# A change to a kernel

A Trainium2 kernel in raw Bass. Each change is traced through the code before it is run; then its result is given, and at the end why.

## The inputs

The reference program's inputs, by name, type and shape:

~~~text
L0_attn_x: float32 [16, 256, 128]
L0_attn_w_qkv: float32 [128, 384]
L0_attn_w_out: float32 [128, 128]
L0_attn_b_out: float32 [128]
L0_attn_proj: float32 [16, 8, 32]
L0_ffn_router_w: float32 [8, 128]
L0_ffn_router_b: float32 [8]
L0_ffn_temperature: float32 [1]
L0_ffn_wg: float32 [8, 128, 256]
L0_ffn_wp: float32 [8, 128, 256]
L0_ffn_wo: float32 [8, 256, 128]
~~~

## The kernel

This version passes the check below. Parts that the changes do not touch are left out, as marked.

~~~python
from contextlib import ExitStack
import concourse.bass as bass
from concourse import mybir
F32 = mybir.dt.float32
F32R = mybir.dt.float32r
I32 = mybir.dt.int32
ALU = mybir.AluOpType
ACT = mybir.ActivationFunctionType
AX_X = mybir.AxisListType.X
P = 128
LN_EPS = 1e-5
DEN_EPS = 1e-6
# ... lines 13 to 16 left out
def build_program(nc, x, wqT, wkT, wv, w_out, b_out, proj, router_wT, router_b, temperature, w_expert, out):
    D = wv.shape[0]
    NT = x.shape[1] // D
    NB = NT // 2
    HEADS, F = 16, proj.shape[1]
    HD = D // HEADS
    E = router_wT.shape[1]
    FF = w_expert.shape[2] // 3
    FC = FF // P
    FEAT = HEADS * F
    CH = FEAT // P
    HC = HEADS // CH
    VC = HC * HD
    AUG = VC + HC
    TOPK = 2
    ST = 256
    SLOT_TILES = (NT * P * TOPK - E) // ST + E
    LOOP = 6
    GROUP = 4
    NG = NT // GROUP
# ... lines 37 to 45 stand in the diff
    USED = D + 2
    SPARE = SLOT_TILES * ST
    TOKENS = NT * P
    slots_x = nc.dram_tensor("slots_x", [SLOT_TILES * ST, DX], F32, kind="Internal").ap()
    rows_y = nc.dram_tensor("rows_y", [SLOT_TILES * ST + TOPK * TOKENS, D], F32, kind="Internal").ap()
    with ExitStack() as ctx:
        def sb(name, shape, dt=F32):
            return ctx.enter_context(nc.sbuf_tensor(name, shape, dt))
        def sem(name):
            return ctx.enter_context(nc.semaphore(name))
# ... lines 56 to 60 left out
        chunk_mask = sb("chunk_mask", [P, AUG])
        rank_of_expert = sb("rank_of_expert", [P, E])
        tile_number = sb("tile_number", [P, SLOT_TILES, E])
# ... lines 64 to 74 stand in the diff
        proj_diag = sb("proj_diag", [P, HEADS, F])
        w_feat_high, w_feat_low = (sb(n, [P, 2, FEAT], F32R) for n in ("w_feat_high", "w_feat_low"))
        xnT_high, xnT_low = (sb(n, [P, NT * P], F32R) for n in ("xnT_high", "xnT_low"))
        router_sb = sb("router_sb", [P, E])
        router_b_sb = sb("router_b_sb", [P, E])
        temp_sb = sb("temp_sb", [P, 1])
        temp_lim = sb("temp_lim", [P, 1])
        inv_temp = sb("inv_temp", [P, 1])
        stats = sb("stats", [P, NT, 6])
        moments = sb("moments", [P, NT, 2])
# ... lines 85 to 91 stand in the diff
        kv_sb = [sb(f"kv_sb{i}", [P, CH, AUG]) for i in range(2)]
        qT_sb = [sb(f"qT_sb{h}", [P, CH * P]) for h in range(2)]
        den = sb("den", [P, 2 * CH, HC])
        inv_den = sb("inv_den", [P, 2 * CH, HC])
        att = sb("att", [P, 2 * P])
        attT = sb("attT", [P, 2 * P])
        W = NT * E
# ... lines 99 to 111 left out
        prefix, start = (sb(n, [P, E, NT]) for n in ("prefix", "start"))
        position, picked = sb("position", [P, W]), [sb(f"picked{k}", [P, W]) for k in range(TOPK)]
        padded_i, whole_i = sb("padded_i", [P, E], I32), sb("whole_i", [P, E], I32)
        end_slot, first_slot = (sb(n, [P, E]) for n in ("end_slot", "first_slot"))
        slot_f = [sb(f"slot_f{k}", [P, NT]) for k in range(TOPK)]
        slot_i = [sb(f"slot_i{k}", [P, NT], I32) for k in range(TOPK)]
        past = sb("past", [P, SLOT_TILES, E])
# ... lines 119 to 124 stand in the diff
        xT_high = [sb(f"xT_high{i}", [P, ST], F32R) for i in range(2)]
        xT_low = [sb(f"xT_low{i}", [P, ST], F32R) for i in range(2)]
        gate_act = [sb(f"gate_act{i}", [P, FC * ST]) for i in range(2)]
        hidden = [sb(f"hidden{i}", [P, FC, ST]) for i in range(2)]
        row_i = sb("row_i", [P, SLOT_TILES, 2], I32)
        bank = [ctx.enter_context(nc.psum_tensor(f"bank{i}", [P, 512], F32)) for i in range(8)]
        V_BANK, Z_BANK, QT_BANK, KV_BANK, ROUTE_BANK = 0, 1, 5, 6, 7
        ND = CH * AUG
        x_landed = [sem(f"x_landed{g}") for g in range(NG)]
        feature_weights_landed, weights_landed, zeros_landed = (
            sem(n) for n in ("feature_weights_landed", "weights_landed", "zeros_landed"))
        zeros_set, consts_set, ident_set, chunk_mask_set = (
            sem(n) for n in ("zeros_set", "consts_set", "ident_set", "chunk_mask_set"))
        head_set, proj_landed = sem("head_set"), sem("proj_landed")
        stats_done, moments_done, std_done, rstd_done, shift_done = (
            sem(n) for n in ("stats_done", "moments_done", "std_done", "rstd_done", "shift_done"))
        xn_by_pool, xn_by_act = sem("xn_by_pool"), sem("xn_by_act")
        xnT_ready, xnT_copied, scores_ready, base_added = (
            sem(n) for n in ("xnT_ready", "xnT_copied", "scores_ready", "base_added"))
        diag_ready, w_feat_ready, w_feat_copied = sem("diag_ready"), sem("w_feat_ready"), sem("w_feat_copied")
# ... lines 145 to 151 stand in the diff
            sem(n) for n in ("attT_ready", "attT_copied", "proj_ready", "acc_added"))
        route_step = sem("route_step")
        row_shifted, row_exped, row_summed, row_lned, row_normed = (
            sem(n) for n in ("row_shifted", "row_exped", "row_summed", "row_lned", "row_normed"))
        cols_in, col_maxed, col_summed, col_lned, col_normed, rows_in = (
            sem(n) for n in ("cols_in", "col_maxed", "col_summed", "col_lned", "col_normed", "rows_in"))
        gates_summed = sem("gates_summed")
        gate_half, gate_quarter = sb("gate_half", [P, W // 2]), sb("gate_quarter", [P, W // 4])
        gates_exped, mask_ready, counts_ready, slots_ready, experts_ready = (
            sem(n) for n in ("gates_exped", "mask_ready", "counts_ready", "slots_ready", "experts_ready"))
        scattered = [sem(f"scattered{i}") for i in range(FLIGHT)]
        w_landed = [sem(f"w_landed{i}") for i in range(LOOP)]
        rows_landed = [sem(f"rows_landed{i}") for i in range(LOOP)]
        y_sent = [sem(f"y_sent{i}") for i in range(YR)]
        meta_set, weights_set, bias_added = sem("meta_set"), sem("weights_set"), sem("bias_added")
        w_high_ready, w_low_ready, xT_high_ready, xT_low_ready = (
            sem(n) for n in ("w_high_ready", "w_low_ready", "xT_high_ready", "xT_low_ready"))
        xT_ready, up_ready, relu_done, hidden_ready, y_ready, y_copied = (
            sem(n) for n in ("xT_ready", "up_ready", "relu_done", "hidden_ready", "y_ready", "y_copied"))
        plane_landed = [[sem(f"plane{k}_landed{g}") for g in range(NG)] for k in range(TOPK)]
        added_by_pool, added_by_dve = sem("added_by_pool"), sem("added_by_dve")
        out_stored = sem("out_stored")
        N_FEATURE_WEIGHTS, N_WEIGHTS = 3, 5
        def routing_tile(j):
            return (j % 2) * NB + j // 2
        def by_tile(t):
            return t[:, :].rearrange("p (i e) -> p i e", e=E)
        def by_expert(t):
            return t[:, :].rearrange("p (e i) -> p i e", e=E)
        def wide(t, n):
# ... lines 182 to 195 stand in the diff
                step(b, b // 2, b % 2, front=b + 1 < NB, back=b < NB)
        def ahead(n, q, r):
# ... lines 198 to 200 left out
        def y_plane(k, g):
            whole = (xn, w_tile)[k][:, :, :].rearrange("p j d -> p (j d)")
            return whole[:, g * GROUP * D:(g + 1) * GROUP * D]
# ... lines 204 to 207 left out
        def store_group(engine, g, added, before):
            engine.wait_ge(added, TOPK * (before + 1))
            cols = slice(g * GROUP * D, (g + 1) * GROUP * D)
            engine.dma_start(out[:, cols], acc[:, g * GROUP:(g + 1) * GROUP, :].rearrange("p j d -> p (j d)"))\
                .then_inc(out_stored, 16)
        def combine(engine, k, g, added, before):
            engine.wait_ge(plane_landed[k][g], 16)
            if k == 1:
                engine.wait_ge(added, TOPK * before + 1)
            tiles = acc[:, g * GROUP:(g + 1) * GROUP, :].rearrange("p j d -> p (j d)")
            engine.tensor_tensor(tiles, y_plane(k, g), tiles, ALU.add).then_inc(added, 1)
        def exists(k):
            return not isinstance(k, int) or k < SLOT_TILES
        def experts(engine, step):
# ... lines 222 to 224 left out
            with engine.Fori(1, last) as q:
                for r in range(LOOP):
                    step(q, r)
            for k in range(LOOP * last, SLOT_TILES):
                step(k // LOOP, k % LOOP)
        block = ctx.enter_context(nc.Block())
        @block.sync
        def _(sp):
            for g in range(NG):
                cols = slice(g * GROUP * D, (g + 1) * GROUP * D)
                sp.dma_start(acc[:, g * GROUP:(g + 1) * GROUP, :].rearrange("p j d -> p (j d)"),
                             x[:, cols]).then_inc(x_landed[g], 16)
            for dst, src in ((wv_sb[:, :], wv), (w_out_sb[:, :], w_out), (b_out_sb[:, :], b_out.broadcast_to([P, D])),
                             (router_b_sb[:, :], router_b.broadcast_to([P, E])),
                             (temp_sb[:, :], temperature.broadcast_to([P, 1]))):
                sp.dma_start(dst, src).then_inc(weights_landed, 16)
            sp.wait_ge(zeros_set, 1)
# ... lines 242 to 248 stand in the diff
                if late(k, LOOP):
                    sp.wait_ge(y_copied, k - LOOP + 1)
                sp.dma_start(x_tile[r][:, :, :],
                             xs[bass.ds(k, 1), :, :, 0:USED].rearrange("a p t d -> (a p) t d"))\
                    .then_inc(rows_landed[r], 16)
            def load_weights(k, q, r):
                sp.reg_load(expert_reg, expert_i[0:1, bass.ds(k, 1)])
                e = bass.ds(sp.snap(expert_reg, min_val=0, max_val=E - 1), 1)
                if late(k, LOOP):
                    sp.wait_ge(y_ready, k - LOOP + 1)
                sp.dma_start(w_tile[:, r, :], w_expert[e, :, :].rearrange("a p n -> (a p) n"))\
                    .then_inc(w_landed[r], 16)
            def expert_step(q, r):
                weights, rows = ahead(LOOP - 1, q, r), ahead(4, q, r)
                if exists(weights[0]) and late(weights[0], LOOP):
# ... lines 264 to 269 stand in the diff
            for i in range(FLIGHT):
                sp.wait_ge(scattered[i], 16 * NT * TOPK // FLIGHT)
            for k in range(4):
                load_rows(*ahead(k, 0, 0))
            experts(sp, expert_step)
            for n in range(YR):
                r = (SLOT_TILES + n) % YR
                sp.wait_ge(y_sent[r], 2 * 16 * len(range(r, SLOT_TILES, YR)))
            planes = rows_y[SPARE:SPARE + TOPK * TOKENS, :].rearrange("(k p j) d -> k p (j d)", k=TOPK, p=P)
            for n in range(NG // 2):
                for g in (n, NG // 2 + n):
                    for k in range(TOPK):
                        sp.dma_start(y_plane(k, g), planes[k, :, g * GROUP * D:(g + 1) * GROUP * D])\
                            .then_inc(plane_landed[k][g], 16)
            for g in range(NG // 2):
                store_group(sp, g, added_by_pool, g)
            sp.wait_ge(out_stored, 16 * NG)
        @block.gpsimd
        def _(pool):
# ... lines 289 to 292 left out
            pool.memset(eps_tile[:, :], LN_EPS).then_inc(consts_set, 1)
            pool.memset(ones[:, :], 1.0).then_inc(consts_set, 1)
# ... lines 295 to 301 stand in the diff
            pool.memset(ident[:, :], 0.0).then_inc(zeros_set, 1)
# ... lines 303 to 316 stand in the diff
            pool.iota(spare_row[:, :], pattern=[[P, 2 * SLOT_TILES]], base=0, channel_multiplier=1,
                      allow_small_or_imprecise_dtypes=True).then_inc(consts_set, 1)
            pool.memset(scan_keep[:, :, 0:1], 0.0).then_inc(consts_set, 1)
            pool.iota(rank_of_expert[:, :], pattern=[[-1, E]], base=E, channel_multiplier=0,
                      allow_small_or_imprecise_dtypes=True).then_inc(consts_set, 1)
            pool.iota(tile_number[:, :, :], pattern=[[ST, SLOT_TILES], [0, E]], base=0, channel_multiplier=0,
                      allow_small_or_imprecise_dtypes=True).then_inc(consts_set, 1)
            for g in range(NG):
                pool.wait_ge(rstd_done, g + 1)
                for t in range(GROUP - BY_ACT):
                    j = g * GROUP + t
                    ins = pool.tensor_scalar(xn[:, j, 0:D], acc[:, j, :], moments[:, j, 0:1], rstd[:, j:j + 1],
                                             ALU.subtract, ALU.mult)
                ins.then_inc(xn_by_pool, 1)
# ... lines 331 to 340 stand in the diff
                j, cols = half_tile(n)
                pool.tensor_tensor(acc[:, j, cols], acc[:, j, cols], xn[:, j, cols], ALU.add).then_inc(base_added, 1)
            def add_bias(n):
                j, cols = half_tile((n + 4 * (EARLY - 1)) % (2 * NT))
                pool.tensor_tensor(acc[:, j, cols], acc[:, j, cols], b_out_sb[:, cols], ALU.add).then_inc(bias_added, 1)
# ... lines 346 to 351 stand in the diff
                half, to = E >> (n + 1), (gate_half, gate_quarter, gate_sum)[n]
                if n >= 1:
                    pool.wait_ge(gates_summed, n)
                to = to[:, :].rearrange("p (i e) -> p i e", e=half)
                pool.tensor_tensor(to, parts[:, :, 0:half], parts[:, :, half:2 * half], ALU.add).then_inc(gates_summed, 1)
# ... lines 357 to 362 stand in the diff
                pool.wait_ge(slots_ready, k + 1)
                if k == 1:
# ... lines 365 to 369 left out
                for j in range(NT):
# ... lines 371 to 374 left out
                    pool.wait_ge(z_shifted, 4 * LOOP_FROM - LEAD + 8 * n // PER_TWO)
# ... lines 376 to 378 left out
            def send_rows(k):
                pool.wait_ge(y_copied, k + 1)
                for t in range(2):
# ... lines 382 to 384 left out
                    for piece in range(n * NT // SLOT_TILES, (n + 1) * NT // SLOT_TILES):
                        add_bias(piece)
                pool.memset(gap[:, k:k + 1], 0.0)
            pool.wait_ge(acc_added, EARLY - 1)
            for k in range(SLOT_TILES):
                send_rows(k)
            pool.wait_ge(bias_added, 2 * NT)
            pool.wait_ge(acc_added, GROUP // 2 * (NG // 2))
# ... lines 393 to 399 stand in the diff
                pe.wait_ge(diag_ready, 1)
                diag = proj_diag[:, :, :].rearrange("p h f -> p (h f)")
                pe.matmul(bank[2][:, :], wkT_sb[:, :], diag, start=True, stop=True).then_inc(w_feat_ready, 1)
                pe.matmul(bank[3][:, :], wqT_sb[:, :], diag, start=True, stop=True).then_inc(w_feat_ready, 1)
            def keep_warm(n, free_bank):
                for _ in range(n):
                    pe.matmul(bank[free_bank][:, 0:P], ones[:, :], ones[:, :], start=True, stop=True)
            def transposes(g):
                if g >= 2:
                    pe.wait_ge(xnT_copied, g - 1)
                pe.wait_ge(xn_by_pool, g + 1)
                pe.wait_ge(xn_by_act, g + 1)
                for t in range(GROUP):
                    mm = pe.transpose(bank[g % 2][:, t * P:(t + 1) * P], xn[:, g * GROUP + t, 0:D], ident[:, :])
                mm.then_inc(xnT_ready, 1)
            def router(g):
                pe.wait_ge(xnT_copied, g + 1)
# ... lines 417 to 423 stand in the diff
            keep_warm(8, 4)
            pe.wait_ge(feature_weights_landed, 16 * N_FEATURE_WEIGHTS)
# ... lines 426 to 432 stand in the diff
            def xT(t, f, half):
                return t[:, (2 * f + half) * P:(2 * f + half + 1) * P]
            def z(n, f):
                if n == 0:
                    pe.wait_ge(xnT_split, f // 2 + 1)
                if late(f, 1):
                    pe.wait_ge(z_shifted, 4 * f + n - 3)
                to, half, qk = bank[Z_BANK + n][:, :], n % 2, n // 2
# ... lines 441 to 456 stand in the diff
                    pe.wait_ge(y_copied, SLOT_TILES)
# ... lines 458 to 464 stand in the diff
                if h == 1 and route:
                    pe.wait_ge(qT_copied, 2 * b + 1)
# ... lines 467 to 469 left out
                elif late(b, 2):
                    pe.wait_ge(acc_added, b - 1)
                for c in range(CH):
                    mm = pe.transpose(bank[qT_bank(h, route)][:, c * P:(c + 1) * P],
                                      feat[par][2 + h][:, c * P:(c + 1) * P], ident[:, :])
                mm.then_inc(qT_ready, 1)
            def numden(b, par):
                pe.wait_ge(qT_copied, 2 * b + 2)
                pe.wait_ge(kv_masked, b + 1)
                for h in range(2):
                    for c in range(CH):
                        at = ND + (h * CH + c) * AUG
                        mm = pe.matmul(bank[KV_BANK][:, at:at + AUG], qT_sb[h][:, c * P:(c + 1) * P],
                                       kv_sb[par][:, c, :], start=True, stop=True)
                mm.then_inc(nd_ready, 1)
            def attention_T(b):
                pe.wait_ge(att_ready, b + 1)
                for h in range(2):
                    mm = pe.transpose(bank[V_BANK][:, (2 + h) * P:(3 + h) * P], att[:, h * P:(h + 1) * P],
                                      ident[:, :])
                mm.then_inc(attT_ready, 1)
            def project(b, last, route):
# ... lines 492 to 494 left out
                for h in range(2):
                    mm = pe.matmul(bank[QT_BANK][:, h * P:(h + 1) * P], attT[:, h * P:(h + 1) * P],
                                   w_out_sb[:, :], start=True, stop=True)
                mm.then_inc(proj_ready, 1)
            def route_link(n):
                part = n % 5
                if n < 0:
                    router(NG - 1)
                elif n >= 5 * SINKHORN_ITERS:
                    if n == 5 * SINKHORN_ITERS + 1:
                        pe.wait_ge(mask_ready, 1)
                        pe.matmul(bank[ROUTE_BANK][:, 0:W], earlier_r[:, :], mask[:, :], start=True, stop=True)
# ... lines 507 to 520 stand in the diff
                                          col_log[:, h * P:(h + 1) * P], ident[:, :])
                    mm.then_inc(rows_in, 1)
            def step(b, b_half, par, front=True, back=True, tail=True, route=False):
                f, f_par = b + 1, 1 - par
# ... lines 525 to 527 left out
                if front:
                    z(0, f)
                elif back:
                    keep_warm(6, ROUTE_BANK)
                if route and b >= 0:
                    route_link(link - 1)
                if front:
                    z(1, f)
                if route:
# ... lines 537 to 539 left out
                    route_link(link + 3)
                    route_link(link + 4)
# ... lines 542 to 552 stand in the diff
                if not front and back:
                    keep_warm(3, ROUTE_BANK)
                if back:
                    qT(0, b, par, route)
                if front and not route:
                    z(2, f)
                if back:
                    qT(1, b, par, route)
                if route and back:
                    route_link(link + LINKS)
                if front and not route:
                    z(3, f)
                if tail:
                    project(b - 1, last=not back, route=route)
                if not front and back:
                    keep_warm(3, Z_BANK)
                if back:
                    numden(b, par)
            pe.wait_ge(xnT_copied, NG)
            pe.wait_ge(w_feat_split, 2)
            attend_early(pe, step)
            def rows_T(k, q, r):
# ... lines 575 to 577 left out
                for t in range(2):
                    mm = pe.transpose(bank[r % 2][:, t * P:(t + 1) * P], x_tile[r][:, t, 0:D], ident[:, :])
                mm.then_inc(xT_ready, 1)
            def up(k, q, r):
                par = r % 2
# ... lines 583 to 586 left out
                for half in range(2):
                    for c in range(FC):
                        cols = slice(half * FF + c * P, half * FF + (c + 1) * P)
                        to = bank[2 + 2 * half + par][:, c * ST:(c + 1) * ST]
                        pe.matmul(to, w_high[par][:, cols], xT_high[par][:, :], start=True, stop=False)
                        pe.matmul(to, w_high[par][:, cols], xT_low[par][:, :], start=False, stop=False)
                        mm = pe.matmul(to, w_low[par][:, cols], xT_high[par][:, :], start=False, stop=True)
                    mm.then_inc(up_ready, 1)
            def down(k, q, r):
                pe.wait_ge(hidden_ready, k + 1)
                if late(k, 2):
                    pe.wait_ge(y_copied, k - 1)
                for t in range(2):
                    for c in range(FC):
                        at = 2 * FF + c * D
                        mm = pe.matmul(bank[6 + r % 2][:, t * D:(t + 1) * D], hidden[r % 2][:, c, t * P:(t + 1) * P],
                                       w_tile[:, r, at:at + D], start=(c == 0), stop=(c == FC - 1))
                mm.then_inc(y_ready, 1)
            def expert_step(q, r):
                if exists(ahead(2, q, r)[0]):
                    rows_T(*ahead(2, q, r))
# ... lines 608 to 620 stand in the diff
        def _(act):
            act.preload_act_table_set(SQRT_TABLE)
# ... lines 623 to 625 left out
            act.wait_ge(consts_set, 1)
            def root(g):
                act.wait_ge(moments_done, g + 1)
                tiles = slice(g * GROUP, (g + 1) * GROUP)
                act.activation(std[:, tiles], moments[:, tiles, 1], ACT.Sqrt, bias=eps_tile[:, :])\
                    .then_inc(std_done, 1)
            def normalise(g):
                act.wait_ge(shift_done, g + 1)
                for j in range((g + 1) * GROUP - BY_ACT, (g + 1) * GROUP):
                    ins = act.activation(xn[:, j, 0:D], acc[:, j, :], ACT.Identity, bias=shift[:, j:j + 1],
                                         scale=rstd[:, j:j + 1])
# ... lines 637 to 643 stand in the diff
                if 1 <= g <= NG:
                    normalise(g - 1)
# ... lines 646 to 648 left out
            def features(n, f, par):
                act.wait_ge(z_shifted, 4 * f + n + 1)
                if late(f, 2):
                    if n < 2:
                        act.wait_ge(kv_ready, f - 1)
# ... lines 654 to 665 stand in the diff
                    act.wait_ge(nd_ready, b)
                act.copy(qT_sb[h][:, :], bank[qT_bank(h, route)][:, :]).then_inc(qT_copied, 1)
            def copy_attT(b):
                act.wait_ge(attT_ready, b + 1)
                if late(b, 1):
                    act.wait_ge(proj_ready, b)
                act.copy(attT[:, :], bank[V_BANK][:, 2 * P:4 * P]).then_inc(attT_copied, 1)
            def route_link(n):
                it, part = n // 5, n % 5
                if n == 5 * SINKHORN_ITERS:
                    act.wait_ge(rows_in, SINKHORN_ITERS)
                    act.activation(gate_exp[:, :], bank[ROUTE_BANK][:, W:2 * W], ACT.Exp).then_inc(gates_exped, 1)
                elif n < 5 * SINKHORN_ITERS:
                    if part == 0:
                        act.wait_ge(row_shifted, it + 1)
                        act.activation(row_exp[:, :], row_shift[:, :], ACT.Exp).then_inc(row_exped, 1)
# ... lines 682 to 693 stand in the diff
                def links(*slots):
                    for n in slots:
                        if route:
                            route_link(link + n)
                links(0)
                if front:
                    features(0, f, f_par)
                links(1, 2)
                if front:
                    features(1, f, f_par)
                links(3, 4)
# ... lines 705 to 724 stand in the diff
                    act.wait_ge(up_ready, 2 * k - 2)
                act.copy(xT_high[r % 2][:, :], bank[r % 2][:, 0:ST]).then_inc(xT_high_ready, 1)
# ... lines 727 to 732 stand in the diff
                    act.wait_ge(hidden_ready, k - 1)
                act.activation(gate_act[r % 2][:, :], bank[2 + r % 2][:, :], ACT.Relu).then_inc(relu_done, 1)
            def expert_step(q, r):
                if exists(ahead(2, q, r)[0]):
                    rows_high(*ahead(2, q, r))
# ... lines 738 to 745 stand in the diff
            experts(act, expert_step)
            attend_late(step)
            for n in range(NG // 2):
                store_group(act, NG // 2 + n, added_by_dve, n)
        @block.vector
        def _(dve):
            dve.memset(chunk_mask[:, :], 0.0).then_inc(chunk_mask_set, 1)
            dve.wait_ge(chunk_mask_set, 1)
            for m in range(HC):
                rows = slice(F * m, F * (m + 1))
                dve.memset(chunk_mask[rows, HD * m:HD * (m + 1)], 1.0).then_inc(chunk_mask_set, 1)
                dve.memset(chunk_mask[rows, VC + m:VC + m + 1], 1.0).then_inc(chunk_mask_set, 1)
            def statistics(g):
                dve.wait_ge(x_landed[g], 16)
                for t in range(GROUP):
                    ins = dve.bn_stats(stats[:, g * GROUP + t, :], acc[:, g * GROUP + t, :])
# ... lines 762 to 786 left out
            for n in range(2):
                dve.wait_ge(w_feat_copied, n + 1)
                dve.tensor_tensor(w_feat_low[:, n, :], bank[2 + n][:, :], w_feat_high[:, n, :].bitcast(F32),
                                  ALU.subtract).then_inc(w_feat_split, 1)
# ... lines 791 to 801 left out
            def mask_kv(b, par):
                dve.wait_ge(kv_ready, b + 1)
                if late(b, 2):
                    dve.wait_ge(nd_ready, b - 1)
                dve.tensor_tensor(kv_sb[par][:, :, :], bank[KV_BANK][:, 0:CH * AUG].rearrange("p (c a) -> p c a", c=CH),
                                  over_tiles(chunk_mask, CH), ALU.mult).then_inc(kv_masked, 1)
            nd = bank[KV_BANK][:, ND:ND + 2 * CH * AUG].rearrange("p (c a) -> p c a", a=AUG)
            def denominators(b):
                dve.wait_ge(nd_ready, b + 1)
                dve.tensor_scalar(den[:, :, :], nd[:, :, VC:AUG], DEN_EPS, None, ALU.add).then_inc(den_step, 1)
            def invert(b):
                dve.wait_ge(den_step, 2 * b + 1)
                dve.reciprocal(inv_den[:, :, :], den[:, :, :]).then_inc(den_step, 1)
            def divide(b):
                dve.wait_ge(den_step, 2 * b + 2)
                if late(b, 1):
                    dve.wait_ge(attT_ready, b)
                dve.tensor_tensor(att[:, :].rearrange("p (c m d) -> p c m d", c=2 * CH, m=HC),
                                  nd[:, :, 0:VC].rearrange("p c (m d) -> p c m d", m=HC),
                                  inv_den[:, :, :].unsqueeze(3).broadcast_to([P, 2 * CH, HC, HD]), ALU.mult)\
                    .then_inc(att_ready, 1)
            def add_projection(b):
                dve.wait_ge(proj_ready, b + 1)
                dve.wait_ge(base_added, 4 * b + 4)
                if late(b, EARLY - 1) and isinstance(b, int):
                    dve.wait_ge(bias_added, 2 * NT - 4 * (EARLY - 1))
                tiles = acc[:, bass.ds(2 * b, 2), :]
                dve.tensor_tensor(tiles, bank[QT_BANK][:, 0:2 * P].rearrange("p (t d) -> p t d", t=2), tiles, ALU.add)\
                    .then_inc(acc_added, 1)
# ... lines 831 to 841 left out
            def route_link(n):
                it, part = n // 5, n % 5
                if n < 5 * SINKHORN_ITERS:
                    if part == 0:
                        if it == 0:
                            dve.wait_ge(scores_ready, NG)
# ... lines 848 to 851 left out
                        else:
                            dve.wait_ge(rows_in, it)
# ... lines 854 to 858 left out
                    elif part == 1:
                        dve.wait_ge(row_exped, it + 1)
                        dve.tensor_reduce(row_sum[:, :], by_tile(row_exp), AX_X, ALU.add).then_inc(row_summed, 1)
                    elif part == 2:
                        dve.wait_ge(row_lned, it + 1)
                        dve.tensor_tensor(by_tile(row_log), by_tile(row_shift), wide(row_ln, E), ALU.subtract)\
                            .then_inc(row_normed, 1)
                    elif part == 3:
                        dve.wait_ge(cols_in, it + 1)
                        dve.tensor_reduce(col_negmax[:, :], bank[ROUTE_BANK][:, 0:W], AX_X, ALU.max, negate=True)\
                            .then_inc(col_maxed, 1)
                    elif part == 4:
                        dve.wait_ge(col_lned, it + 1)
                        dve.tensor_scalar(col_log[:, :], bank[ROUTE_BANK][:, 0:W], col_negmax[:, :], col_ln[:, :],
                                          ALU.add, ALU.subtract).then_inc(col_normed, 1)
# ... lines 874 to 894 left out
            def place():
# ... lines 896 to 913 left out
                dve.tensor_scalar(expert_i[:, :], expert_f[:, :], float(E - 1), None, ALU.min).then_inc(experts_ready, 1)
            def step(b, b_half, par, front=True, back=True, tail=True, route=False):
# ... lines 916 to 956 left out
                if back and route:
                    route_link(link + LINKS)
                    mask_kv(b, par)
                    route_link(link + LINKS + 1)
                if tail:
                    add_projection(b - 1)
                if front and not route:
                    z_shift(3, f)
            dve.wait_ge(chunk_mask_set, 1 + 2 * HC)
            dve.wait_ge(consts_set, CONSTS)
            dve.wait_ge(weights_landed, 16 * N_WEIGHTS)
# ... lines 968 to 977 stand in the diff
                                  ALU.subtract).then_inc(xT_low_ready, 1)
            def multiply(k, q, r):
                dve.wait_ge(relu_done, k + 1)
                dve.wait_ge(up_ready, 2 * k + 2)
                if late(k, 2):
# ... lines 983 to 985 left out
            def copy_y(k, q, r):
                dve.wait_ge(y_ready, k + 1)
                if late(k, YR):
# ... lines 989 to 994 left out
            def weights_low(k, q, r):
                dve.wait_ge(w_high_ready, k + 1)
                if late(k, 2):
# ... lines 998 to 1003 stand in the diff
                    weights_low(*ahead(2, q, r))
# ... lines 1005 to 1025 stand in the diff
    import concourse.bacc as bacc
    from concourse.bass_utils import run_bass_kernel_spmd
    x = np.asarray(L0_attn_x)
    B, T, D = x.shape
    NT = B * T // P
    w_qkv = np.asarray(L0_attn_w_qkv)
    wg, wp, wo = (np.asarray(a) for a in (L0_ffn_wg, L0_ffn_wp, L0_ffn_wo))
    E, _, FF = wg.shape
    wo_rows = wo.reshape(E, FF // P, P, D).transpose(0, 2, 1, 3).reshape(E, P, FF // P * D)
# ... lines 1035 to 1055 left out
~~~

## The check

Each version is built for the chip and then run in the instruction-level simulator with its race detector on. The run must end, and the outputs must be finite and agree with the reference within bounds. A version can fail by a data race, a semaphore race, a deadlock, NaN or inf, wrong values, a read of memory that it has not written, or a refusal by the build. The simulator fills memory that was never written with NaN and refuses most reads of bytes that still belong to an earlier tile.

## Change 1, to the kernel above

~~~diff
--- before.py
+++ after.py
@@ -37,9 +37,9 @@
     BY_ACT = 2
     LOOP_FROM = 2
     LINKS = 8
-    EARLY = 13
+    EARLY = 14
     FLIGHT = 4
-    PER_TWO = 11
+    PER_TWO = 10
     LEAD = 1
     YR = 16
     DX = D + 16
@@ -64,11 +64,10 @@
         scan_keep = sb("scan_keep", [P, E, NT])
         spare_row = sb("spare_row", [P, 2 * SLOT_TILES])
         eps_tile = sb("eps_tile", [P, 1])
-        zeros = sb("zeros", [P, 2 * DX])
         gap = sb("gap", [P, SLOT_TILES])
         acc = sb("acc", [P, NT, D])
         xn = sb("xn", [P, NT, DX])
-        xnT = sb("xnT", [P, NT * P])
+        v_aug = sb("v_aug", [P, NT, CH * AUG])
         wqT_sb, wkT_sb, wv_sb, w_out_sb = (sb(n, [P, D]) for n in ("wqT_sb", "wkT_sb", "wv_sb", "w_out_sb"))
         b_out_sb = sb("b_out_sb", [P, D])
         proj_sb = sb("proj_sb", [P, F])
@@ -85,7 +84,6 @@
         std = sb("std", [P, NT])
         rstd = sb("rstd", [P, NT])
         shift = sb("shift", [P, NT])
-        v_aug = [sb(f"v_aug{i}", [P, 2, CH, AUG]) for i in range(2)]
         neg_max = [sb(f"neg_max{n}", [P, HEADS]) for n in range(4)]
         z_sb = [sb(f"z_sb{n}", [P, FEAT]) for n in range(4)]
         feat = [[sb(f"feat{i}_{n}", [P, FEAT]) for n in range(4)] for i in range(2)]
@@ -119,6 +117,7 @@
         expert_f = sb("expert_f", [P, SLOT_TILES])
         expert_i = sb("expert_i", [P, SLOT_TILES], I32)
         w_tile = sb("w_tile", [P, LOOP, 3 * FF])
+        zeros = w_tile[:, 0, 0:2 * DX]
         x_tile = [sb(f"x_tile{i}", [P, 2, USED]) for i in range(LOOP)]
         w_high = [sb(f"w_high{i}", [P, 2 * FF], F32R) for i in range(2)]
         w_low = [sb(f"w_low{i}", [P, 2 * FF], F32R) for i in range(2)]
@@ -145,7 +144,8 @@
         w_feat_split, xnT_rounded, xnT_split = sem("w_feat_split"), sem("xnT_rounded"), sem("xnT_split")
         z_ready, z_negmax, z_shifted, feat_ready = (
             sem(n) for n in ("z_ready", "z_negmax", "z_shifted", "feat_ready"))
-        v_ready, v_copied, kv_ready, kv_masked = (sem(n) for n in ("v_ready", "v_copied", "kv_ready", "kv_masked"))
+        v_ready, v_copied, ones_set, kv_ready, kv_masked = (
+            sem(n) for n in ("v_ready", "v_copied", "ones_set", "kv_ready", "kv_masked"))
         qT_ready, qT_copied, nd_ready, den_step, att_ready = (
             sem(n) for n in ("qT_ready", "qT_copied", "nd_ready", "den_step", "att_ready"))
         attT_ready, attT_copied, proj_ready, acc_added = (
@@ -182,14 +182,26 @@
             return t[:, :].unsqueeze(2).broadcast_to([P, t.shape[1], n])
         def over_tiles(t, n):
             return t[:, :].unsqueeze(1).broadcast_to([P, n, t.shape[1]])
+        def xnT(j):
+            return v_aug[:, j, 0:P]
+        def xnT_group(g):
+            return v_aug[:, g * GROUP:(g + 1) * GROUP, 0:P]
+        def v_group(g):
+            return v_aug[:, g * GROUP:(g + 1) * GROUP, :].rearrange("p j (c a) -> p (j c) a", a=AUG)
+        def by_token_tile(t):
+            return t.rearrange("p (j d) -> p j d", d=P)
+        def v_bank(g):
+            return bank[(KV_BANK, V_BANK)[g % 2]]
         def qT_bank(h, route):
             return QT_BANK if h == 0 or route else ROUTE_BANK
         def late(v, n):
             return not isinstance(v, int) or v >= n
-        def attend_early(engine, step):
+        def attend_early(engine, step, ahead_of_last=None):
             step(-1, -1, 1, back=False, tail=False, route=True)
             step(0, 0, 0, tail=False, route=True)
             for b in range(1, EARLY):
+                if b == EARLY - 1 and ahead_of_last:
+                    ahead_of_last()
                 step(b, b // 2, b % 2)
         def attend_late(step):
             for b in range(EARLY, NB + 1):
@@ -242,7 +254,7 @@
             ZR = ST * SLOT_TILES // P
             for r in range(0, ZR, 2):
                 rows = slots_x.rearrange("(p r) d -> p (r d)", p=P)
-                sp.dma_start(rows[:, r * DX:(r + 2) * DX], zeros[:, :]).then_inc(zeros_landed, 16)
+                sp.dma_start(rows[:, r * DX:(r + 2) * DX], zeros).then_inc(zeros_landed, 16)
             expert_reg = sp.alloc_register("expert_reg")
             xs = slots_x.rearrange("(k t p) d -> k p t d", t=2, p=P)
             def load_rows(k, q, r):
@@ -264,6 +276,7 @@
                     load_weights(*weights)
                 if exists(rows[0]):
                     load_rows(*rows)
+            sp.wait_ge(zeros_landed, 16 * (ST * SLOT_TILES // P // 2))
             sp.wait_ge(experts_ready, 1)
             for k in range(LOOP):
                 load_weights(*ahead(k, 0, 0))
@@ -295,7 +308,7 @@
             pool.wait_ge(head_set, 1)
             pool.affine_select(out=head_of_row[:, :], in_=head_of_row[:, :], compare_op=ALU.is_ge, fill=0.0, base=0,
                                pattern=[[-HD, HEADS]], channel_multiplier=1).then_inc(head_set, 1)
-            pool.memset(zeros[:, :], 0.0).then_inc(zeros_set, 1)
+            pool.memset(zeros, 0.0).then_inc(zeros_set, 1)
             pool.wait_ge(head_set, 2)
             pool.affine_select(out=head_of_row[:, :], in_=head_of_row[:, :], compare_op=ALU.is_ge, fill=0.0,
                                base=HD - 1, pattern=[[HD, HEADS]], channel_multiplier=-1).then_inc(head_set, 1)
@@ -303,14 +316,12 @@
             pool.memset(xn[:, :, D:DX], 0.0).then_inc(zeros_set, 1)
             pool.memset(earlier[:, :], 1.0).then_inc(zeros_set, 1)
             pool.memset(scan_keep[:, :, :], 1.0).then_inc(zeros_set, 1)
-            for i in range(2):
-                pool.memset(v_aug[i][:, :, :, VC:AUG], 1.0).then_inc(consts_set, 1)
             pool.wait_ge(zeros_set, 5)
             pool.affine_select(out=ident[:, :], in_=ident[:, :], compare_op=ALU.not_equal, fill=1.0, base=0,
                                pattern=[[-1, P]], channel_multiplier=1).then_inc(ident_set, 1)
             pool.affine_select(out=earlier[:, :], in_=earlier[:, :], compare_op=ALU.is_ge, fill=0.0, base=-1,
                                pattern=[[1, P]], channel_multiplier=-1).then_inc(consts_set, 1)
-            pool.wait_ge(consts_set, 5)
+            pool.wait_ge(consts_set, 3)
             pool.tensor_copy(earlier_r[:, :], earlier[:, :]).then_inc(consts_set, 1)
             pool.tensor_copy(ones_r[:, :], ones[:, :]).then_inc(consts_set, 1)
             row_after(0)
@@ -331,10 +342,15 @@
             for g in range(NG):
                 cols = slice(g * GROUP * P, (g + 1) * GROUP * P)
                 pool.wait_ge(xnT_copied, g + 1)
-                pool.tensor_copy(xnT_high[:, cols], xnT[:, cols]).then_inc(xnT_rounded, 1)
+                pool.tensor_copy(by_token_tile(xnT_high[:, cols]), xnT_group(g)).then_inc(xnT_rounded, 1)
                 pool.wait_ge(xnT_rounded, g + 1)
-                pool.tensor_tensor(xnT_low[:, cols], xnT[:, cols], xnT_high[:, cols].bitcast(F32), ALU.subtract)\
+                pool.tensor_tensor(by_token_tile(xnT_low[:, cols]), xnT_group(g), by_token_tile(xnT_high[:, cols].bitcast(F32)),
+                                   ALU.subtract)\
                     .then_inc(xnT_split, 1)
+            def set_ones(g):
+                pool.wait_ge(v_ready, g + 1)
+                pool.wait_ge(xnT_split, g + 1)
+                pool.memset(v_group(g)[:, :, VC:AUG], 1.0).then_inc(ones_set, 1)
             def half_tile(n):
                 return n // 2, slice(n % 2 * D // 2, (n % 2 + 1) * D // 2)
             def add_xn(n):
@@ -346,6 +362,8 @@
             pool.wait_ge(weights_landed, 16 * N_WEIGHTS)
             pool.wait_ge(xn_by_pool, NG)
             pool.wait_ge(xn_by_act, NG)
+            for g in range(NG - 2):
+                set_ones(g)
             pool.wait_ge(gates_exped, 1)
             parts = by_tile(gate_exp)
             for n in range(3):
@@ -357,6 +375,8 @@
                 parts = to
             pool.wait_ge(gates_summed, 3)
             pool.tensor_scalar(gate_sum[:, :], gate_sum[:, :], GATE_EPS, None, ALU.add).then_inc(gates_summed, 1)
+            for g in range(NG - 2, NG):
+                set_ones(g)
             pool.wait_ge(zeros_landed, 16 * (ST * SLOT_TILES // P // 2))
             pool.wait_ge(weights_set, TOPK)
             for k in range(TOPK):
@@ -393,7 +413,7 @@
             for n in range(NG // 2):
                 for k in range(TOPK):
                     combine(pool, k, n, added_by_pool, n)
-        CONSTS = 11
+        CONSTS = 9
         @block.tensor
         def _(pe):
             def feature_weights():
@@ -417,7 +437,7 @@
                 for t in range(GROUP):
                     j = g * GROUP + t
                     i = routing_tile(j)
-                    mm = pe.matmul(bank[ROUTE_BANK][:, i * E:(i + 1) * E], xnT[:, j * P:(j + 1) * P],
+                    mm = pe.matmul(bank[ROUTE_BANK][:, i * E:(i + 1) * E], xnT(j),
                                    router_sb[:, :], start=True, stop=True)
                 mm.then_inc(scores_ready, 1)
             pe.wait_ge(consts_set, 2)
@@ -426,7 +446,7 @@
             feature_weights()
             pe.wait_ge(ident_set, 1)
             for g in range(NG):
-                keep_warm(1, 4)
+                keep_warm(2, 4)
                 transposes(g)
                 if g >= 1:
                     router(g - 1)
@@ -441,16 +461,18 @@
                 pe.matmul(to, xT(xnT_high, f, half), w_feat_high[:, qk, :], start=True, stop=False)
                 pe.matmul(to, xT(xnT_high, f, half), w_feat_low[:, qk, :], start=False, stop=False)
                 pe.matmul(to, xT(xnT_low, f, half), w_feat_high[:, qk, :], start=False, stop=True).then_inc(z_ready, 1)
-            def v(f, par):
-                if late(f, 1):
-                    pe.wait_ge(v_copied, f)
-                for h in range(2):
-                    mm = pe.matmul(bank[V_BANK][:, h * P:(h + 1) * P], xT(xnT, f, h),
-                                   wv_sb[:, :], start=True, stop=True)
+            def values(g):
+                if g == 0:
+                    pe.wait_ge(weights_landed, 16 * N_WEIGHTS)
+                if g >= 2:
+                    pe.wait_ge(v_copied, g - 1)
+                for t in range(GROUP):
+                    mm = pe.matmul(v_bank(g)[:, t * P:(t + 1) * P], xnT(g * GROUP + t), wv_sb[:, :], start=True, stop=True)
                 mm.then_inc(v_ready, 1)
             def kv(b, par):
                 pe.wait_ge(feat_ready, 4 * b + 2)
-                pe.wait_ge(v_copied, b + 1)
+                pe.wait_ge(v_copied, NG - 1 if b == 0 else NG)
+                pe.wait_ge(ones_set, b // 2 + 1)
                 if late(b, 1):
                     pe.wait_ge(att_ready, b)
                 if isinstance(b, int) and b == EARLY:
@@ -458,7 +480,7 @@
                 for c in range(CH):
                     for h in range(2):
                         mm = pe.matmul(bank[KV_BANK][:, c * AUG:(c + 1) * AUG], feat[par][h][:, c * P:(c + 1) * P],
-                                       v_aug[par][:, h, c, :], start=(h == 0), stop=(h == 1))
+                                       v_aug[:, 2 * b + h, c * AUG:(c + 1) * AUG], start=(h == 0), stop=(h == 1))
                 mm.then_inc(kv_ready, 1)
             def qT(h, b, par, route):
                 pe.wait_ge(feat_ready, 4 * b + 3 + h)
@@ -507,14 +529,14 @@
                         pe.matmul(bank[ROUTE_BANK][:, W:2 * W], ones_r[:, :], mask[:, :], start=True, stop=True)\
                             .then_inc(counts_ready, 1)
                 elif part == 2:
-                    keep_warm(3, KV_BANK)
+                    values(2 * (n // 5))
                     pe.wait_ge(row_normed, n // 5 + 1)
                     for h in range(2):
                         mm = pe.transpose(bank[ROUTE_BANK][:, h * P:(h + 1) * P], row_log[:, h * P:(h + 1) * P],
                                           ident[:, :])
                     mm.then_inc(cols_in, 1)
                 elif part == 4:
-                    keep_warm(3, KV_BANK)
+                    values(2 * (n // 5) + 1)
                     pe.wait_ge(col_normed, n // 5 + 1)
                     for h in range(2):
                         mm = pe.transpose(bank[ROUTE_BANK][:, W + h * P:W + (h + 1) * P],
@@ -542,11 +564,10 @@
                     z(3, f)
                     route_link(link + 5)
                     route_link(link + 6)
-                if front:
-                    v(f, f_par)
                 if back:
                     if route:
-                        keep_warm(12, KV_BANK)
+                        values(NG - 2)
+                        values(NG - 1)
                     kv(b, par)
                 if tail:
                     attention_T(b - 1)
@@ -608,13 +629,14 @@
                 if exists(ahead(1, q, r)[0]):
                     up(*ahead(1, q, r))
                 down(*ahead(0, q, r))
-            pe.wait_ge(v_copied, EARLY + 1)
             pe.wait_ge(z_shifted, 4 * (EARLY + 1))
             pe.wait_ge(acc_added, EARLY - 1)
-            pe.wait_ge(att_ready, EARLY)
+            keep_warm(6, 4)
             rows_T(0, 0, 0)
             rows_T(1, 0, 1)
+            keep_warm(4, 4)
             up(0, 0, 0)
+            pe.wait_ge(att_ready, EARLY)
             experts(pe, expert_step)
             attend_late(step)
         @block.scalar
@@ -637,7 +659,7 @@
                 ins.then_inc(xn_by_act, 1)
             def copy_xnT(g):
                 act.wait_ge(xnT_ready, g + 1)
-                act.copy(xnT[:, g * GROUP * P:(g + 1) * GROUP * P], bank[g % 2][:, :]).then_inc(xnT_copied, 1)
+                act.copy(xnT_group(g), by_token_tile(bank[g % 2][:, :])).then_inc(xnT_copied, 1)
             for g in range(NG + 2):
                 if g < NG:
                     root(g)
@@ -654,12 +676,10 @@
                     else:
                         act.wait_ge(qT_ready, 2 * f - 4 + n - 1)
                 act.activation(feat[par][n][:, :], z_sb[n][:, :], ACT.Exp).then_inc(feat_ready, 1)
-            def copy_v(f, par):
-                act.wait_ge(v_ready, f + 1)
-                if late(f, 2):
-                    act.wait_ge(kv_ready, f - 1)
-                act.copy(v_aug[par][:, :, :, 0:VC], bank[V_BANK][:, 0:2 * P]
-                         .rearrange("p (h c v) -> p h c v", h=2, c=CH)).then_inc(v_copied, 1)
+            def copy_values(g):
+                act.wait_ge(v_ready, g + 1)
+                act.wait_ge(xnT_split, g + 1)
+                act.copy(v_group(g)[:, :, 0:VC], v_bank(g)[:, :].rearrange("p (b v) -> p b v", v=VC)).then_inc(v_copied, 1)
             def copy_qT(h, b, route):
                 act.wait_ge(qT_ready, 2 * b + h + 1)
                 if late(b, 1):
@@ -682,12 +702,14 @@
                     elif part == 1:
                         act.wait_ge(row_summed, it + 1)
                         act.activation(row_ln[:, :], row_sum[:, :], ACT.Ln).then_inc(row_lned, 1)
+                        copy_values(2 * it)
                     elif part == 3:
                         act.wait_ge(col_maxed, it + 1)
                         act.activation(col_exp[:, :], bank[ROUTE_BANK][:, 0:W], ACT.Exp, bias=col_negmax[:, :],
                                        accum_out=col_sum[:, :]).then_inc(col_summed, 1)
                         act.wait_ge(col_summed, it + 1)
                         act.activation(col_ln[:, :], col_sum[:, :], ACT.Ln).then_inc(col_lned, 1)
+                        copy_values(2 * it + 1)
             def step(b, b_half, par, front=True, back=True, tail=True, route=False):
                 f, f_par = b + 1, 1 - par
                 link = LINKS * f if route else None
@@ -705,20 +727,19 @@
                 if route:
                     features(2, f, f_par)
                     links(5, 6, 7)
+                if back and route:
+                    copy_values(NG - 2)
+                    copy_values(NG - 1)
                 if back:
                     copy_qT(0, b, route)
                 if tail:
                     copy_attT(b - 1)
-                if route:
-                    copy_v(f, f_par)
                 if back:
                     copy_qT(1, b, route)
                 if front and not route:
-                    copy_v(f, f_par)
                     features(2, f, f_par)
                 if front:
                     features(3, f, f_par)
-            attend_early(act, step)
             def rows_high(k, q, r):
                 act.wait_ge(xT_ready, k + 1)
                 if late(k, 2):
@@ -727,6 +748,9 @@
             def weights_high(k, q, r):
                 act.wait_ge(w_landed[r], 16 * (q + 1))
                 act.copy(w_high[r % 2][:, :], w_tile[:, r, 0:2 * FF]).then_inc(w_high_ready, 1)
+            def first_weights_high():
+                for k in range(2):
+                    weights_high(k, 0, k)
             def relu(k, q, r):
                 act.wait_ge(up_ready, 2 * k + 1)
                 if late(k, 2):
@@ -738,8 +762,7 @@
                     weights_high(*ahead(2, q, r))
                 if exists(ahead(1, q, r)[0]):
                     relu(*ahead(1, q, r))
-            for k in range(2):
-                weights_high(k, 0, k)
+            attend_early(act, step, first_weights_high)
             for k in range(2):
                 rows_high(k, 0, k)
             relu(0, 0, 0)
@@ -968,10 +991,6 @@
             settle(dve.tensor_scalar(temp_lim[:, :], temp_sb[:, :], 0.1, None, ALU.max))
             settle(dve.reciprocal(inv_temp[:, :], temp_lim[:, :]))
             settle(dve.tensor_scalar(router_b_sb[:, :], router_b_sb[:, :], inv_temp[:, :], None, ALU.mult))
-            attend_early(dve, step)
-            denominators(EARLY - 1)
-            invert(EARLY - 1)
-            divide(EARLY - 1)
             def rows_low(k, q, r):
                 dve.wait_ge(xT_high_ready, k + 1)
                 dve.tensor_tensor(xT_low[r % 2][:, :], bank[r % 2][:, 0:ST], xT_high[r % 2][:, :].bitcast(F32),
@@ -998,6 +1017,9 @@
                     dve.wait_ge(up_ready, 2 * k - 2)
                 dve.tensor_tensor(w_low[r % 2][:, :], w_tile[:, r, 0:2 * FF], w_high[r % 2][:, :].bitcast(F32),
                                   ALU.subtract).then_inc(w_low_ready, 1)
+            def first_weights_low():
+                for k in range(2):
+                    weights_low(k, 0, k)
             def expert_step(q, r):
                 if exists(ahead(2, q, r)[0]):
                     rows_low(*ahead(2, q, r))
@@ -1005,21 +1027,31 @@
                 if exists(ahead(1, q, r)[0]):
                     multiply(*ahead(1, q, r))
                 copy_y(*ahead(0, q, r))
+            attend_early(dve, step, first_weights_low)
+            denominators(EARLY - 1)
+            invert(EARLY - 1)
+            divide(EARLY - 1)
             for k in range(2):
                 rows_low(k, 0, k)
-                weights_low(k, 0, k)
             multiply(0, 0, 0)
             dve.wait_ge(base_added, 2 * NT)
             for k in range(SLOT_TILES):
                 expert_step(k // LOOP, k % LOOP)
-            def late_step(b, b_half, par, front, back):
-                step(b, b_half, par, front=front, back=back)
-            attend_late(late_step)
-            dve.wait_ge(bias_added, 2 * NT)
-            dve.wait_ge(acc_added, NB)
-            for n in range(NG // 2):
+            def combine_group(n):
+                dve.wait_ge(acc_added, GROUP // 2 * (NG // 2 + n + 1))
                 for k in range(TOPK):
                     combine(dve, k, NG // 2 + n, added_by_dve, n)
+            for b in range(EARLY, NB):
+                step(b, b // 2, b % 2, front=b + 1 < NB)
+            dve.wait_ge(bias_added, 2 * NT)
+            combine_group(0)
+            denominators(NB - 1)
+            invert(NB - 1)
+            divide(NB - 1)
+            combine_group(1)
+            combine_group(2)
+            add_projection(NB - 1)
+            combine_group(3)
 def kernel(L0_attn_x, L0_attn_w_qkv, L0_attn_w_out, L0_attn_b_out, L0_attn_proj, L0_ffn_router_w, L0_ffn_router_b,
            L0_ffn_temperature, L0_ffn_wg, L0_ffn_wp, L0_ffn_wo):
     import numpy as np
~~~

### Trace

1. The diff in order.
- EARLY 13→14, PER_TWO 11→10.
- `zeros`, `xnT` and the two `v_aug` tiles go. One `v_aug [P, NT, CH*AUG]` comes, and `zeros` becomes `w_tile[:, 0, 0:2*DX]`.
- Semaphore `ones_set` is new, with the views `xnT`, `xnT_group`, `v_group`, `v_bank`.
- `attend_early` gets a hook before its last step.
- SP waits `zeros_landed` before the weight loads.
- Pool: two v_aug memsets removed, `consts_set` wait 5→3, CONSTS 11→9, `set_ones` added.
- PE: `v` becomes `values(g)` on banks 6 and 0. The kv waits change, keep_warm calls change, and the waits before the experts move.
- ACT: `copy_values`, and `first_weights_high` ahead of the last early step.
- DVE: `first_weights_low`, and the tail unrolled with `combine_group`.

2. Sizes. W = 256 and D = P = 128 give E=8, NT=32, NB=16, NG=8, F=32, CH=4, HC=4, VC=32, AUG=36. SLOT_TILES = 8184//256+8 = 39, FF = 256, w_tile rows are 768 wide, DX = 144. SBUF: 1152+16384+2304 bytes leave and 18432 arrive, so usage shrinks. A v_aug row has 144 columns and xnT occupies 0:128. The merge "(j c)" is regular because 144 = 4*36. Bank view: 16 blocks of 32, matching `v_group(g)[:, :, 0:VC]`.

3. Can the zero source be overwritten early? `pool.memset(zeros, 0.0)` is still the first `zeros_set` increment, and SP waits 1. The loop over 78 rows by 2 issues 39 DMAs, so 624 in total. SP now waits 16*(256*39//128//2) = 624 before `load_weights(0)` writes slot 0. It is the full count of all of them, so every read is finished. Closed.

4. Constants. Before `wait_ge(consts_set, 3)` come eps, ones and earlier: 3. After it come earlier_r, ones_r, spare_row, scan_keep, rank and tile_number: 9 in all. This equals CONSTS. PE's wait for 2 still means eps and ones.

5. Who overwrites xnT inside v_aug, and are its readers done? Readers: Pool's high/low split, `router(g)`, `values(g)`. `copy_values(g)` and `set_ones(g)` both wait `v_ready >= g+1` and `xnT_split >= g+1`. Matmuls complete in program order (the Trainium skill, TensorE page). router(g) is issued before values(g): router(7) must give scores_ready 8 for link 0, while values(7) comes in step 0. The two writers touch disjoint columns: 0:32 and 32:36 of each 36. ACT's own earlier write by copy_xnT is ordered through xnT_copied and xnT_split. z reads xnT_high/low only.

6. PSUM for values. g even uses bank 6, g odd bank 0. values(2) waits v_copied 1, so copy 0 is done; values(6) waits 5, values(7) waits 6. Bank 0 was last filled by transposes(6), and PE waits `xnT_copied, NG` before attend_early. kv(0) waits v_copied 7, meaning copy 6 has read bank 6; values(7) sits in bank 0. Does attention_T(0) hit bank 0 too early? It follows kv(1), which waits v_copied 8. Closed.

7. Can ACT and PE wait on each other over values? ACT link 1 does Ln, then copy_values(0). PE link 2 issues values(0) before its row_normed wait. ACT link 3 finishes col_ln, then waits v_ready 2; PE link 4 issues values(1) first. ACT link 6 waits v_ready 3; PE link 7 is in step 0 after z(0,1), whose need is z_shifted 1. ACT link 8 needs PE link 9, reached with z_shifted at most 3. ACT 11 needs PE 12, whose v_copied 3 was met at link 6. ACT 13 needs PE 14 after z(3,1), which wants z_shifted 4, all from f=0. copy_values(6) and (7) need values(6) and (7), which want v_copied 5 and 6, already given by link 13. Some PE and DVE positions (537–539, 916–956) are left out; the needed values come from earlier work. SINKHORN_ITERS is not printed; 16 links over two steps fit 5*3+1, so links cover groups 0–5.

8. ones_set. Pool sets 0–5 before the gates wait and 6, 7 after the gate sums. kv(b) reads tiles 2b and 2b+1, group b//2, and waits b//2+1. kv(0) needs 1; kv(15) needs 8. v_ready 8 does not depend on kv, so no cycle arises.

9. Pacing. The largest wait is 7 + 8*63//10 = 57, below the 60 z shifts of the early part. Before step 13 only 56 have happened, and ACT and DVE then stand at the hook. That hook needs w_landed 0 and 1, which need `zeros_landed` and `experts_ready`, not the scatters. place()'s call is left out, but scatters paced from z_shifted 7 need its slots much earlier. The base_added demand grows by 4 per step against 5 per step of scatter pace, so it stays ahead.

10. Hook bodies. w_high and w_low for k=0,1 have no earlier users. weights_low waits w_high_ready k+1, and ACT does its hook at the same place, before step 13. PE does not need either before `up(0)`.

11. PE before the experts. z_shifted 60 frees banks 1–4, so keep_warm on bank 4 is safe. acc_added 13 implies project(12) and hence copy_attT(12), freeing bank 0 and bank 5. rows_T uses 0 and 1, up(0) uses 2 and 4. DVE may still read bank 6 in divide(13), but down(0) comes after `att_ready, EARLY`. The dropped v_copied wait has no reader of bank 0 left behind.

12. Bias. add_bias begins at half tile 52. add_projection(13..15) waits 64-52 = 12, exactly halves 52–63. Tiles of b up to 12 are covered by Pool's acc_added 13.

13. DVE tail. Steps 14 and 15 leave block 15 pending; denominators, invert, divide and add_projection(15) replace step 16. combine_group waits 10, 12, 14, 16; with 15 done before the last, only group 3 needs add_projection(15), which precedes it. combine_group(0) waits planes from SP, whose y_sent waits do not need divide(15). ACT's stores come after attend_late, also free of a cycle. Combining groups 4–6 does not touch tiles 30, 31.

14. Weighing. The riskiest new access is overwriting xnT in place with v and ones, closed by the `v_ready` and `xnT_split` waits. Next is the zero source in w_tile, closed by the 624 wait. Nothing printed leads to a failure; the residue is link placement in unprinted lines. The forecast is a pass.

Verdict before the run: it passes the check (chance of passing: 86 in 100).

### Result

The version passed the check. It also gave the right result on a Trainium2 chip.

## Why change 1 passed

A near version failed with a data race:

~~~text
RaceCondition: Single-core race (core 0)
READ(wv_sb) without proper synchronization with prior op WRITE(wv_sb) that updates weights_landed to 16, but this READ only waited on weights_landed >= 0. The prior op is SDMA packets on HWDGE queue of SP (qSPDynamicHW) engines 0,1,2,3,4,5,6,7,8,9,10,11,12,13,14,15 (#8 on engine 0).
Prior Instruction I-60 :  SP DMACopy out=[dt.float32@wv_sb_set:[[128, 128], [1, 128]]] in=[dt.float32@wv_dram_set:[[128, 128], [1, 128]]] queue=qSPDynamicHW mode=Copy oob_is_err=True cce_op=AluOpType.bypass single_packet=False ant_dge_precooked=True  update:S[weights_landed]+=16
[cut]
~~~

From that version to this one:

~~~diff
--- before.py
+++ after.py
@@ -463,4 +463,6 @@
                 pe.matmul(to, xT(xnT_low, f, half), w_feat_high[:, qk, :], start=False, stop=True).then_inc(z_ready, 1)
             def values(g):
+                if g == 0:
+                    pe.wait_ge(weights_landed, 16 * N_WEIGHTS)
                 if g >= 2:
                     pe.wait_ge(v_copied, g - 1)
~~~

The easiest place to break was PE's first read of `wv_sb`.

SP loads it with the first of five DMAs that each add 16 to `weights_landed`, and the new `values(0)` waits for `16 * N_WEIGHTS` = 80, the full count. The Trainium skill's DMA page says only the full count means the data has landed.

Before the change, `v(0)` stood in step -1 after `route_link(link + 3)` to `route_link(link + 6)`. PE had then waited `row_normed` 1 and `col_normed` 1. DVE makes those increments only after its own `dve.wait_ge(weights_landed, 16 * N_WEIGHTS)`, so the read was ordered indirectly.

The change calls `values(2 * (n // 5))` at link 2, ahead of `pe.wait_ge(row_normed, n // 5 + 1)`. The waits printed before it concern constants, feature weights, xn and xnT, none of which follows `wv`.

The near version lacks exactly the two added lines. Its message names a READ of `wv_sb` against SP's DMA write, having waited only on `weights_landed >= 0`. The printed part of the message does not name the reading instruction, which is likely the first matmul of `values(0)`. The later groups follow on the same in-order PE queue, so one wait at `g == 0` serves all.

The in-place overwrite of xnT is held by the `v_ready` and `xnT_split` waits.

The trace in hindsight. The pass was reached without the deciding check: steps 5 to 7 follow xnT, the banks and `v_copied` through `values`, but none asks who fills its other operand, `wv_sb`, or mentions the `g == 0` wait of 80. Step 14 ranks the xnT overwrite as riskiest; that risk is real and its closure holds. The recounts agree: 39 zeroing DMAs and 624, 9 constants, a largest pacing wait of 57, and `acc_added` waits of 10, 12, 14 and 16. Step 7 rested on left-out link positions and step 9 on left-out scatter and `place()` lines; the result settles both doubts, as no deadlock appeared.

To carry over. When matmuls are moved ahead of a cross-engine wait on the same queue, check for every operand, weights included, whether that wait was what ordered its load, and look for a direct wait on the DMA's full count.
